# A change to a kernel

A Trainium2 kernel in Tile for eight cores. Each change is traced through the code before it is run; then its result is given, and at the end why.

## The inputs

From the reference program:

~~~python
kernel_name = 'mk_seq_postln_d1_jaxref_r4_db6922'
~~~

The reference program's inputs, by name, type and shape, before any split over the cores:

~~~text
L0_attn_x: bfloat16 [4, 1024, 256]
L0_attn_W_DQ: bfloat16 [256, 64]
L0_attn_W_UQ: bfloat16 [64, 256]
L0_attn_W_QR: bfloat16 [64, 128]
L0_attn_W_DKV: bfloat16 [256, 64]
L0_attn_W_UK: bfloat16 [64, 256]
L0_attn_W_UV: bfloat16 [64, 256]
L0_attn_W_KR: bfloat16 [256, 8]
L0_attn_W_O: bfloat16 [256, 256]
L0_ffn_Wg: bfloat16 [256, 8]
L0_ffn_W1: bfloat16 [8, 256, 512]
L0_ffn_b1: bfloat16 [8, 512]
L0_ffn_W2: bfloat16 [8, 512, 256]
L0_ffn_b2: bfloat16 [8, 256]
~~~

## The kernel

This version passes the check below.

~~~python
import math
import ml_dtypes
import numpy as np
from concourse import bass, mybir
BF = mybir.dt.bfloat16
F32 = mybir.dt.float32
ACTF = mybir.ActivationFunctionType
ALU = mybir.AluOpType
S, D, H, E, F = 1024, 256, 16, 8, 512
NQ = S // 2
EPS = 1e-5
CSC = 1.0 / math.sqrt(24.0)
def input_shard_spec():
    return {"L0_attn_x": (("core_a", "core_b"), None, None)}
def _tables():
    bf = ml_dtypes.bfloat16
    inv = np.repeat(10000.0 ** (-np.arange(0, 8, 2) / 8.0), 2)
    place, krp = np.zeros((128, 4, 128)), np.zeros((128, 128))
    for d in range(8):
        for h in range(H):
            place[h * 8 + d, h // 4, 32 * (h % 4) + 16 + d] = 1.0
        for j in range(4):
            krp[d, 32 * j + 16 + d] = krp[8 + d, 32 * j + 16 + d] = 1.0
    cst = np.concatenate([np.eye(128), place.reshape(128, -1), krp], 1)
    p = np.arange(128)[:, None]
    i = np.arange(64)[None, :]
    tabs = []
    for par in range(2):
        m = np.where(p < 64, i >= p, (i >= p - 64) if par else (i > p - 64)).astype(float)
        cols = [m]
        for c in range(4):
            il = np.arange(64)
            tok = []
            for r in range(2):
                kb = 2 * c + r
                tok += [2 * (64 * kb + il) + par, 2 * (64 * kb + il) + 1 - par]
            ang = np.concatenate(tok)[None] * inv[:, None]
            kt = np.zeros((128, 256))
            kt[0:8], kt[8:16] = np.cos(ang), np.sin(ang)
            aq = (2 * (128 * c + np.arange(128)) + par)[None] * np.tile(inv, 16)[:, None]
            cols += [kt, np.cos(aq), np.sin(aq)]
        tabs.append(np.concatenate(cols, 1))
    return cst.astype(bf), np.stack(tabs).astype(bf)
LAT = {"PE": 200.0, "ACT": 170.0, "DVE": 155.0, "POOL": 160.0, "SP": 1900.0, "IN": 0.0}
class Buf:
    def __init__(self, cls, shape, dtype, name):
        self.cls, self.shape, self.dtype, self.name = (cls,) if isinstance(cls, str) else cls, shape, dtype, name
        self.ops, self.slot, self.tile, self.left = [], None, None, 0
    def __getitem__(self, k):
        return self.tile[k]
class Plan:
    def __init__(self, slots, pools, start):
        self.start, self.slots, self.pools = start, slots, pools
        self.ops, self.lw, self.rd = [], {}, {}
    def buf(self, cls, shape, dtype, name):
        return Buf(cls, shape, dtype, name)
    def op(self, key, alts, r=(), w=(), at=0.0, until=math.inf):
        o = dict(key=key, alts=alts, at=at, until=until, deps=set(), bufs=[], done=None, i=len(self.ops))
        for x in r:
            o["deps"] |= {(p, 1) for p in self.lw.get(x, ())}
        for x in w:
            o["deps"] |= {(p, 1) for p in self.lw.get(x, ())} | {(p, 0) for p in self.rd.get(x, ())}
        for x in w:
            self.lw[x], self.rd[x] = [o["i"]], []
        for x in r:
            self.rd.setdefault(x, []).append(o["i"])
        for x in list(r) + list(w):
            if isinstance(x, Buf) and x not in o["bufs"]:
                o["bufs"].append(x)
                x.left += 1
        self.ops.append(o)
        return o["i"]
    def run(self):
        engs = ("PE", "ACT", "DVE", "POOL", "SP", "IN")
        free = {e: self.start.get(e, 0.0) for e in engs}
        slot_at = {c: [0.0] * n for c, n in self.slots.items()}
        todo = sorted(self.ops, key=lambda o: (o["key"], o["i"]))
        ops, order, t = self.ops, [], 0.0
        def ready(o, eng):
            v = o["at"]
            for p, raw in o["deps"]:
                q = ops[p]
                if q["done"] is None:
                    return None
                v = max(v, q["done"] + (LAT[q["eng"]] if q["eng"] != eng else (130.0 if raw and eng in ("DVE", "ACT", "POOL") else 0.0)))
            for b in o["bufs"]:
                if b.slot is None:
                    v = max(v, min(min(slot_at[c]) for c in b.cls))
            return v
        while todo:
            nxt, placed = math.inf, False
            for o in [o for o in todo if o["until"] <= t]:
                todo.remove(o)
                for b in o["bufs"]:
                    b.left -= 1
                    if b.left == 0 and b.slot is not None:
                        slot_at[b.slot[0]][b.slot[1]] = t
            for o in todo:
                if any(ops[p]["done"] is None for p, _ in o["deps"]):
                    continue
                best = None
                for eng, ns, fn in o["alts"]:
                    v = max(ready(o, eng), free[eng])
                    if v <= t:
                        best = (eng, ns, fn)
                        break
                    nxt = min(nxt, v)
                if best is None:
                    continue
                eng, ns, fn = best
                for b in o["bufs"]:
                    if b.slot is None:
                        b.slot = min(((c, s) for c in b.cls for s in range(len(slot_at[c]))), key=lambda cs: slot_at[cs[0]][cs[1]])
                        slot_at[b.slot[0]][b.slot[1]] = math.inf
                o["eng"], o["start"], o["done"], o["fn"] = eng, t, t + ns, fn
                free[eng] = t + ns
                for b in o["bufs"]:
                    b.left -= 1
                    if b.left == 0:
                        slot_at[b.slot[0]][b.slot[1]] = t + ns + LAT[eng]
                order.append(o)
                todo.remove(o)
                placed = True
                break
            if not placed:
                if nxt is math.inf:
                    raise RuntimeError("no schedule: %s" % todo[0]["key"])
                t = nxt
        self.end = max(o["done"] for o in order)
        for o in order:
            for b in o["bufs"]:
                if b.tile is None:
                    b.tile = self.pools[b.slot[0]].tile(b.shape, b.dtype, tag="%s%d" % b.slot, bufs=1, name=b.name)
            o["fn"]()
def mm(n):
    return max(26.0, n * 0.513 + 2.5)
def act(n):
    return 50 + 0.833 * n
def dv(n, rate=1):
    return (62 + n / rate) / 0.96
def kernel(tc, ins, outs):
    nc = tc.nc
    out = outs[0]
    cst_np, tab_np = _tables()
    cst_d = nc.inline_tensor(cst_np, name="kcst")
    tab_d = nc.inline_tensor(tab_np, name="ktab")
    pid = nc.sync.partition_id()
    par = pid % 2
    x = ins["L0_attn_x"]
    ET = mybir.EngineType
    V_, A_, G_, T_ = nc.vector, nc.scalar, nc.gpsimd, nc.tensor
    with (
        tc.sbuf_pool(name="w", bufs=1) as wp,
        tc.sbuf_pool(name="work", bufs=2) as kp,
        tc.psum_pool(name="ps", bufs=1) as ps_,
        tc.manual_schedule(engines={ET.PE, ET.Activation, ET.DVE, ET.Pool, ET.SP}),
    ):
        def W(shape, name, dt=BF):
            return wp.tile(shape, dt, name=name)
        xo, xh = W([128, 4, D], "xo"), W([128, 4, D], "xh")
        xv = x[0, :, :].rearrange("(t p two) d -> two p t d", two=2, p=128)
        tab = W([128, tab_np.shape[2]], "tab")
        mask = tab[:, 0:64]
        def ld_x(a, b):
            nc.sync.dma_start(out=xo[:, a:b], in_=xv[bass.ds(par, 1), :, a:b, :])
            nc.sync.dma_start(out=xh[:, a:b], in_=xv[bass.ds(1 - par, 1), :, a:b, :])
        ld_x(0, 1)
        nc.sync.dma_start(out=tab[:, 0:576], in_=tab_d[bass.ds(par, 1), :, 0:576])
        cst = W([128, cst_np.shape[1]], "cst")
        ident = cst[:, 0:128]
        placeq = [cst[:, 128 + 128 * g : 256 + 128 * g] for g in range(4)]
        placek = cst[:, 640:768]
        wdq = W([128, 2, 128], "wdq")
        wkv = W([128, 2, 128], "wkv")
        wuv = W([128, 256], "wuv")
        wq = W([128, H, 32], "wq")
        wqr = W([128, 2, 128], "wqr")
        wk = W([128, H, 32], "wk")
        nc.scalar.dma_start(out=cst[:, 0:128], in_=cst_d[:, 0:128])
        zt = W([128, 512], "zt")
        V_.memset(zt[:], 0.0)
        V_.memset(wdq[:, :, 64:128], 0.0)
        V_.memset(wkv[:, :, 0:64], 0.0)
        V_.memset(wqr[64:128], 0.0)
        V_.memset(wq[:], 0.0)
        V_.memset(wk[:], 0.0)
        nc.scalar.dma_start(out=wdq[:, :, 0:64], in_=ins["L0_attn_W_DQ"][:, :].rearrange("(k p) n -> p k n", p=128))
        nc.scalar.dma_start(out=wkv[:, :, 64:128], in_=ins["L0_attn_W_DKV"][:, :].rearrange("(k p) n -> p k n", p=128))
        nc.gpsimd.dma_start(out=wkv[:, :, 0:8], in_=ins["L0_attn_W_KR"][:, :].rearrange("(k p) n -> p k n", p=128))
        nc.gpsimd.dma_start(out=wqr[0:64, 0, :], in_=ins["L0_attn_W_QR"][:, :])
        nc.gpsimd.dma_start(out=wq[0:64, :, 0:16], in_=ins["L0_attn_W_UQ"][:, :].rearrange("c (h d) -> c h d", d=16))
        nc.gpsimd.dma_start(out=wk[64:128, :, 0:16], in_=ins["L0_attn_W_UK"][:, :].rearrange("c (h d) -> c h d", d=16))
        nc.scalar.dma_start(out=cst[:, 128:], in_=cst_d[:, 128:])
        nc.scalar.dma_start(out=wuv[64:128, :], in_=ins["L0_attn_W_UV"][:, :])
        QT = [W([128, 4, 128], "QT%d" % t) for t in range(4)]
        KT = [W([128, 4, 256], "KT%d" % c) for c in range(4)]
        V = [W([128, 2, H, 17], "V%d" % c) for c in range(4)]
        G_.memset(wuv[0:64, :], 0.0)
        fixed = {"PZ": [W([128, 2, 512], "PZ%d" % i) for i in range(6)], "csK": [W([128, 256], "csK%d" % i) for i in range(2)]}
        for i in range(2):
            V_.memset(fixed["csK"][i][0:64], 0.0)
        for c in range(4):
            G_.memset(V[c][:, :, :, 16:17], 1.0)
        for i in range(6):
            G_.memset(fixed["PZ"][i][:, :, 0:64], 0.0)
        wo = W([128, 2, D], "wo")
        wg = W([128, 2, E], "wg")
        b1r = W([32, 128], "b1r")
        b2s = W([128, D], "b2s")
        w1 = [W([128, 2, 2, F], "w1_%d" % i) for i in range(4)]
        w2 = [W([128, 2, 4, D], "w2_%d" % i) for i in range(4)]
        ld_x(1, 2)
        nc.sync.dma_start(out=tab[:, 576:], in_=tab_d[bass.ds(par, 1), :, 576:])
        ld_x(2, 4)
        nc.sync.dma_start(out=wo[:], in_=ins["L0_attn_W_O"][:, :].rearrange("(k p) n -> p k n", p=128))
        nc.sync.dma_start(out=wg[:], in_=ins["L0_ffn_Wg"][:, :].rearrange("(k p) n -> p k n", p=128))
        nc.sync.dma_start(out=b1r[:], in_=ins["L0_ffn_b1"][:, :].rearrange("e (t p) -> (e t) p", p=128))
        G_.memset(b2s[:], 0.0)
        nc.sync.dma_start(out=b2s[0:8, :], in_=ins["L0_ffn_b2"][:, :])
        for i in range(4):
            e = 2 * i
            nc.sync.dma_start(out=w1[i][:], in_=ins["L0_ffn_W1"][e : e + 2, :, :].rearrange("e (k p) f -> p e k f", p=128))
            nc.sync.dma_start(out=w2[i][:], in_=ins["L0_ffn_W2"][e : e + 2, :, :].rearrange("e (k p) f -> p e k f", p=128))
        iota8 = W([128, 8], "iota8", F32)
        for e in range(E):
            G_.memset(iota8[:, e : e + 1], float(e))
        nhalf = W([128, 1], "nhalf", F32)
        G_.memset(nhalf[:], -0.5)
        pbp = [W([128, 128], "pbp%d" % t) for t in range(4)]
        for t in range(4):
            G_.memset(pbp[t][:], 0.0)
        slots = {"xsc": 2, "xP": 2, "xPT": 2, "PZ": 6, "csK": 2, "S": 1, "O": 1, "Y": 1, "M": 2}
        for nm, n in (("P", 8), ("xT", 2), ("csQ", 2), ("r1", 2), ("rk", 2), ("rq", 2), ("hs", 6)):
            slots[nm] = n
        for nm, n in (("at", 2), ("aT", 2), ("sml", 8), ("pT", 2)):
            slots[nm] = n
        class Fixed:
            def tile(self, shape, dtype, tag, bufs, name):
                return fixed[tag[:-1]][int(tag[-1])]
        pools = {c: (ps_ if c in ("S", "O", "Y", "M") else Fixed() if c in fixed else kp) for c in slots}
        slots["ix"] = 2
        pools["ix"] = kp
        cur = [Plan(slots, pools, {"POOL": 6500.0, "DVE": 2200.0, "ACT": 3600.0})]
        def op(*a, **k):
            return cur[0].op(*a, **k)
        def buf(*a):
            return cur[0].buf(*a)
        def pe(key, ns, fn, r=(), w=(), at=0.0):
            return op(key, [("PE", ns, fn)], r, w, at)
        def dve(key, ns, fn, r=(), w=(), at=0.0):
            return op(key, [("DVE", ns, fn)], r, w, at)
        def land(name, ns):
            op(-1, [("IN", 0.0, lambda: None)], (), [name], at=ns)
        for nm, ns in (("id", 3600), ("wdq", 4300), ("x0", 4800), ("wkv", 4700), ("wqr", 4600), ("tab0", 5600), ("wq", 5400), ("wk", 6200)):
            land(nm, ns)
        for nm, ns in (("place", 6000), ("wuv", 6000), ("x1", 7200), ("tab1", 8500), ("x2", 9500), ("x3", 9500), ("wo", 10500), ("wg", 10500)):
            land(nm, ns)
        for nm, ns in (("b1r", 11000), ("b2", 11500)):
            land(nm, ns)
        for i in range(4):
            land("w1_%d" % i, 14000 + 3200 * i)
            land("w2_%d" % i, 15600 + 3200 * i)
        wu = buf("Y", [128, 512], F32, "wu")
        for i in range(9):
            pe(-1000, 427, lambda: T_.matmul(wu[:], zt[:, 0:128], zt[:], start=True, stop=True), [], [wu], at=700)
        for i in range(120):
            op(
                1e9,
                [("PE", mm(256), lambda: T_.matmul(wu[:, 0:256], zt[:, 0:128], zt[:, 0:256], start=True, stop=True))],
                [],
                [wu],
                until=17000.0,
            )
        def rot_q():
            V_.tensor_scalar_mul(wqr[0:64, 1, 0::2], wqr[0:64, 0, 1::2], -1.0)
            V_.tensor_copy(wqr[0:64, 1, 1::2], wqr[0:64, 0, 0::2])
        def rot_k():
            V_.tensor_scalar_mul(wkv[:, :, 8:16:2], wkv[:, :, 1:8:2], -1.0)
            V_.tensor_copy(wkv[:, :, 9:16:2], wkv[:, :, 0:8:2])
        def place_k():
            V_.tensor_copy(
                wk[0:16].rearrange("c (g j) d -> c g (j d)", g=4), placek[0:16].unsqueeze(1).to_broadcast([16, 4, 128])
            )
        dve(-1, 160, rot_k, ["wkv"], ["wkv"])
        dve(-1, 160, rot_q, ["wqr"], ["wqr"])
        dve(-1, 200, place_k, ["wk", "place"], ["wk"])
        base = [0, 4, 8, 16, 24]
        def copy_op(key, n, o, i, r, w, first="DVE"):
            alts = [("DVE", dv(n), lambda: V_.tensor_copy(o(), i())), ("ACT", act(n), lambda: A_.copy(o(), i()))]
            op(key, alts if first == "DVE" else alts[::-1], r, w)
        def chunk(c):
            key = 10 * (base[c] - 7) if c else -100
            tb = tab[:, 64 + 512 * c : 64 + 512 * c + 512]
            tk = "tab0" if c == 0 else "tab1"
            xT = [buf("xT", [128, 2, 2, 64], BF, "xT%d" % k) for k in range(2)]
            for k in range(2):
                tp = buf("M", [128, 2, 128], BF, "tp")
                def tr(k=k, tp=tp):
                    for hf, src in ((0, xo), (1, xh)):
                        T_.transpose(tp[:, hf, :], src[:, c, k * 128 : (k + 1) * 128], ident)
                pe(key, 2 * mm(128), tr, ["x%d" % c, "id"], [tp])
                copy_op(
                    key,
                    256,
                    lambda k=k: xT[k][:].rearrange("p r h i -> p h r i"),
                    lambda tp=tp: tp[:].rearrange("p h (r i) -> p h r i", i=64),
                    [tp],
                    [xT[k]],
                )
            def xf(k):
                return xT[k][:].rearrange("p r h i -> p (r h i)")
            cp = buf("M", [128, 256], F32, "cp")
            def f_c():
                for k in range(2):
                    T_.matmul(cp[:], wkv[:, k, :], xf(k), start=k == 0, stop=k == 1)
            pe(key, 2 * mm(256), f_c, [xT[0], xT[1], "wkv"], [cp])
            qc = buf("M", [128, 128], F32, "qc")
            def f_qc():
                for k in range(2):
                    T_.matmul(qc[:].rearrange("p (r i) -> p r i", i=64), wdq[:, k, :], xT[k][:, :, 0, :], start=k == 0, stop=k == 1)
            pe(key, 2 * mm(128), f_qc, [xT[0], xT[1], "wdq"], [qc])
            csK = buf("csK", [128, 256], BF, "csK")
            dve(key, dv(256), lambda: V_.tensor_mul(csK[0:16], cp[0:16], tb[0:16, 0:256]), [cp, tk], [csK])
            copy_op(key, 256, lambda: csK[64:128], lambda: cp[64:128], [cp], ["csk%d" % c, csK], "ACT")
            csQ = buf("csQ", [128, 128], BF, "csQ")
            copy_op(key, 128, lambda: csQ[:], lambda: qc[:], [qc], [csQ])
            qp = buf("M", [128, 2, 128], F32, "qp")
            def f_qr():
                for i in range(2):
                    T_.matmul(qp[:, i], wqr[:, i, :], csQ[:], start=True, stop=True)
            pe(key, 2 * mm(128), f_qr, [csQ, "wqr"], [qp])
            r1 = buf("r1", [128, 2, 128], BF, "r1")
            rq = buf("rq", [128, 128], BF, "rq")
            dve(key, dv(256), lambda: V_.tensor_mul(r1[:], qp[:], tb[:, 256:512].rearrange("p (a b) -> p a b", a=2)), [qp, tk], [r1])
            dve(key, dv(128, 2), lambda: V_.tensor_add(rq[:], r1[:, 0], r1[:, 1]), [r1], [rq])
            for gp in range(2):
                kq = key + gp
                qg = buf("M", [128, 2, 128], F32, "qg")
                def f_q(gp=gp, qg=qg):
                    for i in range(2):
                        g = 2 * gp + i
                        T_.matmul(qg[:, i], wq[:, 4 * g : 4 * g + 4, :].rearrange("c h d -> c (h d)"), csQ[:], start=True, stop=False)
                        T_.matmul(qg[:, i], placeq[g], rq[:], start=False, stop=True)
                pe(kq, 4 * mm(128), f_q, [csQ, rq, "wq", "place"], [qg])
                copy_op(kq, 256, lambda gp=gp: QT[c][:, 2 * gp : 2 * gp + 2, :], lambda qg=qg: qg[:], [qg], ["QT%d.%d" % (c, gp)], "ACT")
                kp_ = buf("M", [128, 2, 256], F32, "kps")
                def f_k(gp=gp, kp_=kp_):
                    for i in range(2):
                        g = 2 * gp + i
                        T_.matmul(kp_[:, i], wk[:, 4 * g : 4 * g + 4, :].rearrange("c h d -> c (h d)"), csK[:], start=True, stop=True)
                pe(kq, 2 * mm(256), f_k, [csK, "wk"], [kp_])
                copy_op(kq, 512, lambda gp=gp: KT[c][:, 2 * gp : 2 * gp + 2, :], lambda kp_=kp_: kp_[:], [kp_], ["KT%d.%d" % (c, gp)])
            vps = buf("M", [128, 2, 256], F32, "vps")
            def f_v():
                for r in range(2):
                    T_.matmul(vps[:, r], csK[:, 128 * r : 128 * r + 128], wuv[:], start=True, stop=True)
            pe(key + 2, 2 * mm(256), f_v, [csK, "wuv"], [vps])
            copy_op(
                key + 2,
                512,
                lambda: V[c][:, :, :, 0:16],
                lambda: vps[:].rearrange("p r (h d) -> p r h d", d=16),
                [vps],
                ["V%d" % c],
            )
        b1t = W([128, 32], "b1t", F32)
        b1p = buf("M", [128, 32], BF, "b1p")
        pe(60, 130, lambda: T_.transpose(b1p[:], b1r[:], cst[0:32, 0:32]), ["b1r", "id"], [b1p])
        dve(60, dv(32), lambda: V_.tensor_copy(b1t[:], b1p[:]), [b1p], ["b1t"])
        ost = {}
        def attention(t):
            n_all = 16 * (2 * t + 2)
            cnt = [0]
            o = buf("O", [128, H, 17], F32, "o_ps")
            ost[t] = o
            full = list(range(2 * t))
            groups = [full[:2]] + ([full[2:]] if t > 1 else [])
            steps = [(g, first, kbs) for first, kbs in enumerate(groups) for g in range(4)]
            for si, (g, later, kbs) in enumerate(steps):
                key = 10 * (base[t] + si)
                if later:
                    segs = [(kb, 128 * i, 128 * i, 0) for i, kb in enumerate(kbs)]
                    lo, hi = 0, 128 * len(kbs)
                else:
                    segs = [(2 * t + 1, 0, 64, 64), (2 * t, 128, 128, 0)] + [(kb, 256 + 128 * i, 256 + 128 * i, 0) for i, kb in enumerate(kbs)]
                    lo, hi = 64, 256 + 128 * len(kbs)
                s = buf("S", [128, 4, 512], F32, "s_ps")
                def qk(s=s, segs=segs, g=g):
                    for kb, p0, c0, q0 in segs:
                        kc = 128 * (kb % 2)
                        for j in range(4):
                            r = slice(32 * j, 32 * j + 32)
                            T_.matmul(
                                s[:, j, c0 : c0 + 128 - q0], KT[kb // 2][r, g, kc : kc + 128], QT[t][r, g, q0:128], start=True, stop=True
                            )
                pe(
                    key,
                    220 + (hi - lo) * 0.513,
                    qk,
                    ["KT%d.%d" % (ck, g // 2) for ck in sorted({kb // 2 for kb, _, _, _ in segs})] + ["QT%d.%d" % (t, g // 2)],
                    [s],
                )
                for hf in range(2):
                    P = buf("P" if later else "PZ", [128, 2, 512], BF, "P")
                    op(
                        key,
                        [
                            (
                                "ACT",
                                act(2 * (hi - lo)),
                                lambda s=s, P=P, hf=hf, lo=lo, hi=hi: A_.activation(
                                    P[:, :, lo:hi], s[:, 2 * hf : 2 * hf + 2, lo:hi], ACTF.Exp, scale=CSC
                                ),
                            )
                        ],
                        [s],
                        [P],
                    )
                    if not later:
                        def mk(eng, P=P):
                            seg = P[:, :, 64:192].rearrange("p j (a b) -> p j a b", b=64)
                            eng.tensor_mul(seg, seg, mask.unsqueeze(1).unsqueeze(1).to_broadcast([128, 2, 2, 64]))
                        al = [("DVE", dv(256, 2), lambda f=mk: f(V_))]
                        if t:
                            al = [("POOL", 640, lambda f=mk: f(G_))] + al
                        op(key, al, [P, "tab0"], [P])
                    def pv(P=P, segs=segs, g=g, hf=hf):
                        for kb, p0, c0, q0 in segs:
                            for i in range(2):
                                h = 4 * g + 2 * hf + i
                                T_.matmul(
                                    o[:, h, :],
                                    P[:, i, p0 : p0 + 128],
                                    V[kb // 2][:, kb % 2, h, :],
                                    start=cnt[0] == 0,
                                    stop=cnt[0] == n_all - 1,
                                    skip_group_check=True,
                                )
                                cnt[0] += 1
                    pe(key, 27.0 * 2 * len(segs), pv, [P] + ["V%d" % ck for ck in sorted({kb // 2 for kb, _, _, _ in segs})], [o])
        def ln(key, dst, src, r, w, g):
            sm = buf("sml", [128, 16], F32, "lnsm")
            dve(key, dv(256), lambda: V_.bn_stats(sm[:, 0:6], src()), r, [sm])
            dve(key, 75, lambda: V_.bn_aggr(sm[:, 6:8], sm[:, 0:6]), [sm], [sm])
            dve(key, 70, lambda: V_.tensor_scalar_add(sm[:, 8:9], sm[:, 7:8], EPS), [sm], [sm])
            op(key, [("POOL", 460, lambda: G_.tensor_tensor(sm[:, 9:10], sm[:, 8:9], nhalf[:], ALU.pow))], [sm], [sm])
            dve(key, dv(256), lambda: V_.tensor_scalar(dst(), src(), sm[:, 6:7], sm[:, 9:10], ALU.subtract, ALU.mult), [sm] + r, w)
        x1 = [W([128, D], "x1_%d" % t) for t in range(4)]
        x1T = [W([128, 2, n], "x1T%d" % i) for i, n in enumerate((256, 128, 128))]
        pb = [W([128, 8], "pb%d" % t, F32) for t in range(4)]
        acc = [W([128, D], "acc%d" % t, F32) for t in range(4)]
        xT_of = {0: (0, 0), 1: (0, 128), 2: (1, 0), 3: (2, 0)}
        okb = W([128, 4, H], "okb")
        ones = W([128, 128], "ones")
        G_.memset(ones[:], 1.0)
        lim = W([128, 4], "lim", F32)
        G_.iota(lim[:], pattern=[[256, 4]], base=2, channel_multiplier=2, allow_small_or_imprecise_dtypes=True)
        dve(50, 100, lambda: V_.reciprocal(lim[:], lim[:]), [], ["lim"], 16000)
        dve(50, 200, lambda: V_.tensor_scalar_mul(lim[:], lim[:], 5000.0), ["lim"], ["lim"])
        def post(t, routed=True, check=True):
            key = 10 * base[t + 1] - 5
            o = ost[t]
            sm = buf("sml", [128, 72], F32, "sm")
            rd = sm
            at = buf("at", [128, H, 16], BF, "at")
            dve(key, 165, lambda: V_.reciprocal(sm[:, 0:16].unsqueeze(2), o[:, :, 16:17]), [o], [sm])
            dve(
                key,
                dv(256),
                lambda: V_.tensor_mul(at[:], o[:, :, 0:16], sm[:, 0:16].unsqueeze(2).to_broadcast([128, H, 16])),
                [o, sm],
                [at],
            )
            if check:
                dve(key + 1, 80, lambda: V_.tensor_scalar(sm[:, 16:32], sm[:, 0:16], 1e-7, None, ALU.is_ge), [sm], [sm])
                dve(
                    key + 1,
                    80,
                    lambda: V_.scalar_tensor_tensor(okb[:, t, :], sm[:, 0:16], lim[:, t : t + 1], sm[:, 16:32], ALU.is_le, ALU.mult),
                    [sm, "lim"],
                    ["ok%d" % t],
                )
            ap = buf("M", [128, 2, 128], BF, "aT_ps")
            def f_t():
                atf = at[:].rearrange("p h d -> p (h d)")
                for k in range(2):
                    T_.transpose(ap[:, k, :], atf[:, 128 * k : 128 * k + 128], ident)
            pe(key, 2 * mm(128), f_t, [at], [ap])
            aT = buf("aT", [128, 2, 128], BF, "aT")
            copy_op(key, 256, lambda: aT[:], lambda: ap[:], [ap], [aT])
            wps = buf("M", [128, 256], F32, "w_ps")
            def f_wo():
                T_.matmul(wps[:], ident, xo[:, t, :], start=True, stop=False)
                for k in range(2):
                    T_.matmul(wps[:], aT[:, k, :], wo[:, k, :], start=False, stop=k == 1)
            pe(key, 3 * mm(256), f_wo, [aT, "wo"], [wps])
            ln(key, lambda: x1[t][:], lambda: wps[:], [wps], ["x1_%d" % t], None)
            xt = buf("M", [128, 2, 128], BF, "xt_ps")
            def f_xt():
                for k in range(2):
                    T_.transpose(xt[:, k, :], x1[t][:, 128 * k : 128 * k + 128], ident)
            pe(key, 2 * mm(128), f_xt, ["x1_%d" % t], [xt])
            ui, uo = xT_of[t]
            copy_op(key, 256, lambda: x1T[ui][:, :, uo : uo + 128], lambda: xt[:], [xt], ["x1T%d" % t])
            if routed:
                route(t)
        def route(t):
            key = 10 * base[t + 1] - 5
            ui, uo = xT_of[t]
            lps = buf("M", [128, 8], F32, "l_ps")
            def f_l():
                for k in range(2):
                    T_.matmul(lps[:], x1T[ui][:, k, uo : uo + 128], wg[:, k, :], start=k == 0, stop=k == 1)
            key += 2
            pe(key, 60, f_l, ["x1T%d" % t, "wg"], [lps])
            sr = buf("sml", [128, 64], F32, "sr")
            lg, mx, ixf, ex, m1 = (sr_ for sr_ in (slice(0, 8), slice(8, 16), slice(24, 32), slice(32, 40), slice(40, 48)))
            ixb = buf("ix", [128, 8], mybir.dt.uint32, "ixb")
            def f1():
                V_.tensor_copy(sr[:, lg], lps[:])
            def f2():
                V_.max(sr[:, mx], sr[:, lg])
            def f3():
                V_.tensor_scalar_mul(sr[:, 48:49], sr[:, 8:9], -1.0)
            def f4():
                A_.activation(sr[:, ex], sr[:, lg], ACTF.Exp, bias=sr[:, 48:49], accum_out=sr[:, 49:50])
            def f5():
                V_.max_index(ixb[:], sr[:, mx], sr[:, lg])
            def f6():
                V_.tensor_copy(sr[:, ixf], ixb[:])
            def f7():
                V_.tensor_scalar(sr[:, m1], iota8[:], sr[:, 24:25], None, ALU.is_equal)
            def f8():
                V_.scalar_tensor_tensor(sr[:, m1], iota8[:], sr[:, 25:26], sr[:, m1], ALU.is_equal, ALU.add)
            def f9():
                V_.reciprocal(sr[:, 50:51], sr[:, 49:50])
            def f10():
                V_.scalar_tensor_tensor(pb[t][:], sr[:, ex], sr[:, 50:51], sr[:, m1], ALU.mult, ALU.mult)
            def f11():
                V_.tensor_copy(pbp[t][:, 0:8], pb[t][:])
            dve(key, 80, f1, [lps], [sr])
            dve(key, 80, f2, [sr], [sr])
            dve(key, 80, f3, [sr], ["nm%d" % t, sr])
            dve(key, 80, f5, [sr], [ixb])
            op(key, [("ACT", 100, f4)], [sr], [sr])
            dve(key, 80, f6, [ixb], [sr])
            dve(key, 130, f7, [sr], [sr])
            dve(key, 130, f8, [sr], [sr])
            dve(key, 80, f9, [sr], [sr])
            dve(key, 130, f10, [sr], ["pb%d" % t])
            dve(key, 80, f11, ["pb%d" % t], ["pbp%d" % t])
            key += 1
            pt = buf("M", [128, 128], BF, "pt_ps")
            pT = buf("pT", [128, 128], BF, "pT")
            pe(key, mm(128), lambda: T_.transpose(pt[:], pbp[t][:], ident), ["pbp%d" % t], [pt])
            copy_op(key, 128, lambda: pT[:], lambda: pt[:], [pt], [pT])
            bps = buf("M", [128, 256], F32, "b_ps")
            pe(key, mm(256), lambda: T_.matmul(bps[:], pT[:], b2s[:], start=True, stop=True), [pT, "b2"], [bps])
            dve(key, dv(256), lambda: V_.tensor_add(acc[t][:], bps[:], x1[t][:]), [bps, "x1_%d" % t], ["acc%d" % t])
        def moe(ui, tiles, key):
            nt, n = len(tiles), 128 * len(tiles)
            hb = {}
            def first(e):
                for f0 in (0, 2):
                    h = buf(("M", "S") if ui == 2 else "M", [128, 2, n], F32, "h_ps")
                    hs = buf("hs", [128, 2, n], BF, "hs")
                    hb[e, f0] = hs
                    def f_w1(h=h, f0=f0):
                        for i in range(2):
                            for k in range(2):
                                T_.matmul(
                                    h[:, i],
                                    w1[e // 2][:, e % 2, k, 128 * (f0 + i) : 128 * (f0 + i) + 128],
                                    x1T[ui][:, k, :],
                                    start=k == 0,
                                    stop=k == 1,
                                )
                    def ev(is_act, h=h, hs=hs, f0=f0):
                        for i in range(2):
                            b = b1t[:, 4 * e + f0 + i : 4 * e + f0 + i + 1]
                            if is_act:
                                A_.activation(hs[:, i], h[:, i], ACTF.Relu, bias=b)
                            else:
                                V_.tensor_scalar(hs[:, i], h[:, i], b, 0.0, ALU.add, ALU.max)
                    k_ = key + 10 * e
                    pe(k_, 4 * mm(n), f_w1, ["x1T%d" % t for t in tiles] + ["w1_%d" % (e // 2)], [h])
                    op(
                        k_,
                        [("ACT", 2 * act(n), lambda f=ev: f(True)), ("DVE", 2 * dv(n), lambda f=ev: f(False))],
                        [h, "b1t"],
                        [hs],
                    )
            def second(e):
                k_ = key + 10 * e + 1
                for i, t in enumerate(tiles):
                    y = buf(("Y", "S") if ui else "Y", [128, 256], F32, "y_ps")
                    def f_w2(y=y, i=i):
                        for f in range(4):
                            T_.matmul(y[:], hb[e, f // 2 * 2][:, f % 2, 128 * i : 128 * i + 128], w2[e // 2][:, e % 2, f, :], start=f == 0, stop=f == 3)
                    def f_a(y=y, t=t):
                        V_.scalar_tensor_tensor(acc[t][:], y[:], pb[t][:, e : e + 1], acc[t][:], ALU.mult, ALU.add)
                    pe(k_, 4 * mm(256), f_w2, [hb[e, 0], hb[e, 2], "w2_%d" % (e // 2)], [y])
                    dve(k_ - 5, dv(256) + 60, f_a, [y, "pb%d" % t, "acc%d" % t], ["acc%d" % t])
            first(0)
            for e in range(E):
                if e + 1 < E:
                    first(e + 1)
                second(e)
            obs = obt[ui]
            for i, t in enumerate(tiles):
                ln(key + 90, lambda i=i: obs[:, i, :], lambda t=t: acc[t][:], ["acc%d" % t], ["ob%d.%d" % (ui, i)], None)
        unit = ([0, 1], [2], [3])
        obt = [W([128, len(u), 256], "ob%d" % i) for i, u in enumerate(unit)]
        evt = [W([128, 8, len(u) * 256], "ev%d" % i) for i, u in enumerate(unit)]
        evt2 = [W([128, 8, len(u) * 256], "ex%d" % i) for i, u in enumerate(unit)]
        def send(ui, evt=evt):
            tiles, ev_t, obs = unit[ui], evt[ui], obt[ui]
            nt = len(tiles)
            def f():
                with tc.collective(replica_groups=[list(range(8))], shared_outs=[ev_t[:]], sems=1) as cc:
                    (rv,) = cc.sems
                    inc = cc.remote_dma_broadcast_einops(
                        ev_t[:], obs[:].rearrange("p a b -> p (a b)"), remote_sem=rv, repeat="R p f -> S p R f"
                    )
                    cc.wait_inc(rv, inc, acquire=[ev_t[:]])
                for i, t in enumerate(tiles):
                    o = out[:, :, :].rearrange("b (t p two) d -> t p b two d", t=4, p=128, two=2)[t]
                    src = ev_t[:, :, 256 * i : 256 * i + 256].rearrange("p (b two) d -> p b two d", two=2)
                    if nt == 2:
                        for two in range(2):
                            nc.sync.dma_start(out=o[:, :, two], in_=src[:, :, two])
                    elif ui == 2:
                        nc.sync.dma_start(out=o[:, 0:2], in_=src[:, 0:2])
                        nc.scalar.dma_start(out=o[:, 2:4], in_=src[:, 2:4])
                    else:
                        nc.sync.dma_start(out=o, in_=src)
            op(1500 + ui, [("POOL", 1500, f)], ["ob%d.%d" % (ui, i) for i in range(nt)], ["sent%d" % ui])
        mskn, mska = W([128, 2, 128], "mskn"), W([128, 2, 128], "mska", F32)
        def exact_masks():
            m2 = buf("P", [128, 2, 64], BF, "m2")
            mp = buf("M", [128, 128], BF, "mp")
            def f1():
                for i in range(2):
                    V_.tensor_copy(m2[:, i, :], mask)
            def f2():
                V_.memset(mskn[:, 0, :], 1.0)
                V_.memset(mskn[:, 1, :], 0.0)
                V_.tensor_copy(mskn[0:64, 0, :], mp[0:64])
                V_.tensor_copy(mskn[64:128, 1, :], mp[64:128])
                V_.tensor_scalar(mska[:], mskn[:], -1.0, 30000.0, ALU.add, ALU.mult)
            dve(0, 400, f1, [], [m2])
            pe(0, 100, lambda: T_.transpose(mp[:], m2[:].rearrange("p a b -> p (a b)"), ident), [m2], [mp])
            dve(0, 800, f2, [mp], ["mskn"])
        def attention_exact(t):
            nk = 256 * (t + 1)
            o = buf("O", [128, H, 17], F32, "o_ps")
            ost[t] = o
            for h in range(H):
                g, r = h // 4, slice(32 * (h % 4), 32 * (h % 4) + 32)
                s = buf("S", [128, 1024], F32, "s_ps")
                def f_s(s=s, g=g, r=r):
                    for c in range(t + 1):
                        T_.matmul(s[:, 256 * c : 256 * c + 256], QT[t][r, g, :], KT[c][r, g, :], start=True, stop=True)
                pe(0, 600, f_s, [], [s])
                sc = buf("xsc", [128, 1024], F32, "xsc")
                P = buf("xP", [128, 1024], BF, "xP")
                sm = buf("sml", [128, 4], F32, "xm")
                def f_v(s=s, sc=sc, sm=sm):
                    V_.tensor_scalar(sc[:, 0:nk], s[:, 0:nk], 80.0, -80.0, ALU.min, ALU.max)
                    last = sc[:, nk - 256 : nk].rearrange("p (r k) -> p r k", r=2)
                    V_.tensor_mul(last, last, mskn[:])
                    V_.tensor_add(last, last, mska[:])
                    V_.reduce_max(sm[:, 0:1], sc[:, 0:nk], mybir.AxisListType.X)
                    V_.tensor_scalar_mul(sm[:, 1:2], sm[:, 0:1], -CSC)
                dve(0, 3000, f_v, [s, "mskn"], [sc, sm])
                op(
                    0,
                    [("ACT", 900, lambda P=P, sc=sc, sm=sm: A_.activation(P[:, 0:nk], sc[:, 0:nk], ACTF.Exp, scale=CSC, bias=sm[:, 1:2]))],
                    [sc, sm],
                    [P],
                )
                tp = buf("Y", [128, 8, 128], BF, "xtp")
                PT = buf("xPT", [128, 8, 128], BF, "xPT")
                def f_t(P=P, tp=tp):
                    for kb in range(2 * t + 2):
                        T_.transpose(tp[:, kb, :], P[:, 128 * kb : 128 * kb + 128], ident)
                def f_o(PT=PT, h=h):
                    for kb in range(2 * t + 2):
                        T_.matmul(
                            o[:, h, :],
                            PT[:, kb, :],
                            V[kb // 2][:, kb % 2, h, :],
                            start=h == 0 and kb == 0,
                            stop=h == H - 1 and kb == 2 * t + 1,
                            skip_group_check=True,
                        )
                pe(0, 500, f_t, [P], [tp])
                dve(0, 600, lambda PT=PT, tp=tp: V_.tensor_copy(PT[:, 0 : 2 * t + 2], tp[:, 0 : 2 * t + 2]), [tp], [PT])
                pe(0, 250, f_o, [PT], [o])
        for c in range(4):
            chunk(c)
        for t in range(4):
            attention(t)
            post(t)
        moe(0, [0, 1], 1000)
        moe(1, [2], 1200)
        moe(2, [3], 1400)
        for ui in range(3):
            send(ui)
        flag = W([128, 4], "flag", mybir.dt.int32)
        fmine, fall = W([128, 2], "fmine"), W([128, 8, 2], "fall")
        fsm = W([128, 2], "fsm", F32)
        def f_flag():
            V_.tensor_reduce(fsm[:], okb[:].rearrange("p (a t) h -> p a (t h)", a=2), mybir.AxisListType.X, ALU.add)
            V_.tensor_copy(fmine[:], fsm[:])
        def f_send():
            with tc.collective(replica_groups=[list(range(8))], shared_outs=[fall[:]], sems=1) as cc:
                (rv,) = cc.sems
                inc = cc.remote_dma_broadcast_einops(fall[:], fmine[:], remote_sem=rv, repeat="R p f -> S p R f")
                cc.wait_inc(rv, inc, acquire=[fall[:]])
        dve(1390, 250, f_flag, ["ok%d" % t for t in range(4)], ["fmine"])
        op(1390, [("POOL", 1500, f_send)], ["fmine"], ["fsent"])
        op(1390, [("IN", 4500, lambda: None)], ["fsent"], ["fall"])
        fps = buf(("M", "S"), [128, 16], F32, "fps")
        pe(1395, 60, lambda: T_.matmul(fps[:], ones[:], fall[:].rearrange("p r f -> p (r f)"), start=True, stop=True), ["fall"], [fps])
        fs2 = buf("sml", [128, 4], F32, "fs2")
        dve(1395, 130, lambda: V_.reduce_sum(fs2[:, 0:1], fps[:], mybir.AxisListType.X), [fps], [fs2])
        dve(1395, 80, lambda: V_.tensor_scalar(flag[:, 0:1], fs2[:, 0:1], -1.0, 65536.0, ALU.mult, ALU.add), [fs2], ["flag"])
        regs = {}
        def f_load():
            regs["bad"] = nc.values_load(
                flag[0:1, 0:1], min_val=0, max_val=65536, skip_runtime_bounds_check_because="65536 minus a count of at most 65536 ones"
            )
        op(1395, [("IN", 100, f_load)], ["flag"], ["bad"], at=0)
        cur[0].run()
        with tc.If(regs["bad"] > 0):
            cur[0] = Plan(slots, pools, {})
            exact_masks()
            for t in range(4):
                attention_exact(t)
                post(t, check=False)
            moe(0, [0, 1], 1000)
            moe(1, [2], 1200)
            moe(2, [3], 1400)
            for ui in range(3):
                send(ui, evt2)
            cur[0].run()
~~~

## The check

Each version is built for the chip and then run in the instruction-level simulator with its race detector on. The run must end, and the outputs must be finite and agree with the reference within bounds. A version can fail by a data race, a semaphore race, a deadlock, NaN or inf, wrong values, a read of memory that it has not written, or a refusal by the build. The simulator fills memory that was never written with NaN and refuses most reads of bytes that still belong to an earlier tile. Tile gives a tile its slot at its first write; tiles of one tag take their slots in the order in which the code first writes them, while other ready work may be reordered; a deadlock over slots is found when the kernel is built.

## Change 1, to the kernel above

~~~diff
--- before.py
+++ after.py
@@ -49,8 +49,8 @@
     def __getitem__(self, k):
         return self.tile[k]
 class Plan:
-    def __init__(self, slots, pools, start):
-        self.start, self.slots, self.pools = start, slots, pools
+    def __init__(self, slots, pools, late, start):
+        self.start, self.slots, self.pools, self.late = start, slots, pools, late
         self.ops, self.lw, self.rd = [], {}, {}
     def buf(self, cls, shape, dtype, name):
         return Buf(cls, shape, dtype, name)
@@ -73,7 +73,19 @@
     def run(self):
         engs = ("PE", "ACT", "DVE", "POOL", "SP", "IN")
         free = {e: self.start.get(e, 0.0) for e in engs}
-        slot_at = {c: [0.0] * n for c, n in self.slots.items()}
+        slot_at = {c: [math.inf if c in self.late else 0.0] * n for c, n in self.slots.items()}
+        users = {}
+        for o in self.ops:
+            for b in o["bufs"]:
+                for c in b.cls:
+                    users.setdefault(c, set()).add(id(b))
+        def release(b, at):
+            slot_at[b.slot[0]][b.slot[1]] = at
+            for c in b.cls:
+                users[c].discard(id(b))
+                for lc, src in self.late.items():
+                    if src == c and not users[c]:
+                        slot_at[lc] = [at] * self.slots[lc]
         todo = sorted(self.ops, key=lambda o: (o["key"], o["i"]))
         ops, order, t = self.ops, [], 0.0
         def ready(o, eng):
@@ -94,7 +106,7 @@
                 for b in o["bufs"]:
                     b.left -= 1
                     if b.left == 0 and b.slot is not None:
-                        slot_at[b.slot[0]][b.slot[1]] = t
+                        release(b, t)
             for o in todo:
                 if any(ops[p]["done"] is None for p, _ in o["deps"]):
                     continue
@@ -117,7 +129,7 @@
                 for b in o["bufs"]:
                     b.left -= 1
                     if b.left == 0:
-                        slot_at[b.slot[0]][b.slot[1]] = t + ns + LAT[eng]
+                        release(b, t + ns + LAT[eng])
                 order.append(o)
                 todo.remove(o)
                 placed = True
@@ -238,9 +250,20 @@
             def tile(self, shape, dtype, tag, bufs, name):
                 return fixed[tag[:-1]][int(tag[-1])]
         pools = {c: (ps_ if c in ("S", "O", "Y", "M") else Fixed() if c in fixed else kp) for c in slots}
+        slots["T"] = 4
+        tail = {}
+        class Tail:
+            def tile(self, shape, dtype, tag, bufs, name):
+                if "t" not in tail:
+                    tail["t"] = ps_.tile([128, 4, 512], F32, tag="S0", bufs=1, name="tail")
+                n = math.prod(shape[1:])
+                v = tail["t"][:, int(tag[-1]), 0:n]
+                return v.rearrange("p (a b) -> p a b", a=shape[1]) if len(shape) == 3 else v
+        pools["T"] = Tail()
         slots["ix"] = 2
         pools["ix"] = kp
-        cur = [Plan(slots, pools, {"POOL": 6500.0, "DVE": 2200.0, "ACT": 3600.0})]
+        late = {"T": "S"}
+        cur = [Plan(slots, pools, late, {"POOL": 6500.0, "DVE": 2200.0, "ACT": 3600.0})]
         def op(*a, **k):
             return cur[0].op(*a, **k)
         def buf(*a):
@@ -562,7 +585,7 @@
             hb = {}
             def first(e):
                 for f0 in (0, 2):
-                    h = buf(("M", "S") if ui == 2 else "M", [128, 2, n], F32, "h_ps")
+                    h = buf(("M", "T") if ui == 2 else "M", [128, 2, n], F32, "h_ps")
                     hs = buf("hs", [128, 2, n], BF, "hs")
                     hb[e, f0] = hs
                     def f_w1(h=h, f0=f0):
@@ -593,7 +616,7 @@
             def second(e):
                 k_ = key + 10 * e + 1
                 for i, t in enumerate(tiles):
-                    y = buf(("Y", "S") if ui else "Y", [128, 256], F32, "y_ps")
+                    y = buf(("Y", "T") if ui == 2 else "Y", [128, 256], F32, "y_ps")
                     def f_w2(y=y, i=i):
                         for f in range(4):
                             T_.matmul(y[:], hb[e, f // 2 * 2][:, f % 2, 128 * i : 128 * i + 128], w2[e // 2][:, e % 2, f, :], start=f == 0, stop=f == 3)
@@ -721,7 +744,7 @@
         dve(1390, 250, f_flag, ["ok%d" % t for t in range(4)], ["fmine"])
         op(1390, [("POOL", 1500, f_send)], ["fmine"], ["fsent"])
         op(1390, [("IN", 4500, lambda: None)], ["fsent"], ["fall"])
-        fps = buf(("M", "S"), [128, 16], F32, "fps")
+        fps = buf("M", [128, 16], F32, "fps")
         pe(1395, 60, lambda: T_.matmul(fps[:], ones[:], fall[:].rearrange("p r f -> p (r f)"), start=True, stop=True), ["fall"], [fps])
         fs2 = buf("sml", [128, 4], F32, "fs2")
         dve(1395, 130, lambda: V_.reduce_sum(fs2[:, 0:1], fps[:], mybir.AxisListType.X), [fps], [fs2])
@@ -734,7 +757,8 @@
         op(1395, [("IN", 100, f_load)], ["flag"], ["bad"], at=0)
         cur[0].run()
         with tc.If(regs["bad"] > 0):
-            cur[0] = Plan(slots, pools, {})
+            tail.clear()
+            cur[0] = Plan(slots, pools, late, {})
             exact_masks()
             for t in range(4):
                 attention_exact(t)
~~~

### Trace

1. The hunks in order.
   - `Plan.__init__` gains `late`.
   - `run` starts the slots of late classes at `math.inf`, builds `users`, and defines `release`.
   - Both places that freed a slot now call `release`.
   - Class `T` is added: four slots, all views of one `[128, 4, 512]` F32 tile on tag `S0`, made by `Tail`.
   - `late = {"T": "S"}` is passed to both plans.
   - `h_ps` of `moe(2)` goes from M/S to M/T. `y_ps` goes from Y/S (ui 1 and 2) to Y for ui 1 and Y/T for ui 2.
   - `fps` goes from M/S to M.
   - `tail.clear()` runs before the second plan.

2. PSUM space. `S0` already held `s_ps`, `[128, 4, 512]` F32 = 8192 bytes, 4 banks. `tail` has the same shape, tag and `bufs=1`, so the tag does not grow. O is 16*17*4 = 1088 bytes, one bank; Y one bank; M two slots of at most 2048 bytes (`kps`). That is 4+1+1+2 = 8 banks, unchanged.

3. Views. The tag is `"%s%d" % b.slot`, so "T0".."T3", and `int(tag[-1])` picks the second index, a 2048-byte row, one bank per view. For `h_ps` with ui 2 the shape is `[128, 2, 128]`: `n` = 256, then `rearrange("p (a b) -> p a b", a=2)`. For `y_ps` the shape is `[128, 256]` and the flat view is returned. Later code uses `h[:, i]` and `y[:]` on these access patterns. Indexing an access pattern already occurs at `tb[0:16, 0:256]` and, with an integer, at `o[:, :, two]`. Each matmul output is at most 256 columns inside one bank, which the Trainium skill's PSUM page requires.

4. Can a T view be written while an `s_ps` tile is still needed? T slots are `inf` until `users["S"]` is empty. `users` counts every Buf with S in `cls`; after this diff those are only the attention `s` buffers. Main plan: 4 + 4 + 8 + 8 = 24 of them. First trip: the first `s` has one QK and two Exp ops, so `left` is 3; after the second Exp `release` discards one id and 23 remain. Middle trip: T stays `inf`. Last trip: the set empties and `slot_at["T"] = [at] * 4` with `at = t + ns + LAT`. No S buffer can come later, so the four slots are not reset while in use. In `order`, all S ops precede the first T op, so `tail` is requested after the last `s_ps`. Tile makes the first write to tag `S0` wait for the release of that last tile, whose Exp reads are its accessors. The stale tile is never touched again.

5. Is reuse of a T slot ordered? All users are accesses to one tile, and Tile tracks read-after-write and write-after-read within it. Example: `T_.matmul(h[:, i], ...)` into bank 0, `A_.activation(hs[:, i], h[:, i], ...)`, then a `y` written into bank 0. The last write overlaps bytes read by ACT in an earlier-emitted instruction, so it gets a wait. The planner's times are estimates and are not relied on. For ACT in bank 0 and PE in bank 1, the PSUM page states that different banks do not collide; same-bank pairs of two engines are serialized inside a tensor.

6. Written bits. `h`: for i = 0, k = 0 has `start`, k = 1 accumulates; then i = 1 starts and clears the bank's bits, after group 0 has finished. `y`: four matmuls, start on f = 0. No second open group shares that bank, since each bank is one T slot. Every element read, 256 columns, was written first; columns 256..511 and any unused bank are not read.

7. `release` details. `users[c]` exists for every `c` of a Buf that has an op. `wu` has class Y: its dropped ops reach `release(b, t)`, which touches Y only, and `late` maps only S. `math.inf` stays the same object through `min` and `max`, so `nxt is math.inf` still works. `slots["T"]` is set before the Plan and `pools["T"]` explicitly.

8. Second plan. `tail.clear()` forces a new tile. Exact S users are 16 heads * 4 tiles = 64 buffers of `[128, 1024]`, 4096 bytes, in `S0`. The first such tile follows the main `tail` on the tag, and the new `tail` follows the 64th. Without the clear an old tile would be used after its successor; the clear closes that.

9. Can the planner get stuck ("no schedule")? The hold-and-wait cycle is: both M slots held by `h` waiting for `hs` (6 slots), `hs` waiting for a `y` slot, `y` waiting for `acc`, `acc` waiting for `bps` in M. For ui 1 the second `y` place is gone. A stick needs, with Y held, 8 evacuated `h` and 2 more waiting: 10 `h` between `x1T2` and `bps`. At 4*mm(128) = 273 ns each plus one `y` at 535 ns, that is about 3.3 us when PE does nothing else.
   The route chain: about 260 for the logits, some ten dependent DVE steps of 210 to 260, the Exp, then transpose and copy, roughly 3.4 us. That is close enough to matter.

10. Competition in step 9. In the main plan `moe(0)` (keys 1000 to 1071) precedes `moe(1)` on PE and for `hs`; its PE work alone is 32*535 = 17 us, and `w1_3` lands at 23600, so `moe(1)` does not get an empty machine. `attention(3)`, keys 160 up, also takes PE and ACT first. `moe(0)` has the same M and Y-only structure before and after. In the exact plan S is nearly always held by key-0 attention while `moe(1)` waits, so the lost alternative was seldom available there. The full schedule cannot be run out by hand; a small build risk stays.

11. `moe(2)` in the same cycle. With M2, T4 and Y, a stick needs 8+2a evacuated and 6-a waiting `h`, at least 14 of 16, against 11 or 12 with the single S slot. It is looser once attention is over. Before that, M and Y still serve it, and the T slots only open later. `fps` on M alone holds a slot for one matmul and one reduce, with nothing behind it.

12. Collectives and sends keep their keys and dependencies, and all cores emit one program, so a different plan order stays equal across cores. `ob`, `ev` and `ex` are not altered.

13. Weighing. No race, unwritten read or illegal operand follows. The riskiest new access is the first T matmul into the old `s_ps` banks, closed by `if src == c and not users[c]` plus tag `S0` with `bufs=1`. What remains is the unproven planner stick for `moe(1)`. A pass is the likely outcome.

Verdict before the run: it passes the check (chance of passing: 85 in 100).

### Result

The version passed the check.

## Why change 1 passed

A near version deadlocked:

~~~text
concourse.bass_interp.DeadlockException: Deadlock detected!
Tile s_ps_2098 (needed by I-2099, InstMatmult from kernel.py::686) is waiting for a slot of tag 'S0' of pool 'ps' (bufs=1); all of that tag's slots are held by tail_1746.
If the tiles on a line above must be live at the same time, raise bufs= for their tag or give some of them another tag.
Core 0, ins I-2101, InstMatmult from kernel.py::675 deadlocked waiting for instruction I-2099, InstMatmult from kernel.py::686 to start in instruction I-2101
Core 0, ins I-2104, InstTensorCopy from kernel.py::671 deadlocked waiting for instruction I-2101, InstMatmult from kernel.py::675 to complete in instruction I-2104
[cut]
~~~

From that version to this one:

~~~diff
--- before.py
+++ after.py
@@ -586,5 +586,5 @@
             def first(e):
                 for f0 in (0, 2):
-                    h = buf(("M", "T"), [128, 2, n], F32, "h_ps")
+                    h = buf(("M", "T") if ui == 2 else "M", [128, 2, n], F32, "h_ps")
                     hs = buf("hs", [128, 2, n], BF, "hs")
                     hb[e, f0] = hs
@@ -617,5 +617,5 @@
                 k_ = key + 10 * e + 1
                 for i, t in enumerate(tiles):
-                    y = buf(("Y", "T"), [128, 256], F32, "y_ps")
+                    y = buf(("Y", "T") if ui == 2 else "Y", [128, 256], F32, "y_ps")
                     def f_w2(y=y, i=i):
                         for f in range(4):
@@ -758,4 +758,5 @@
         cur[0].run()
         with tc.If(regs["bad"] > 0):
+            tail.clear()
             cur[0] = Plan(slots, pools, late, {})
             exact_masks()
~~~

The riskiest place is the second plan, inside `tc.If(regs["bad"] > 0)`. `tail["t"]` is a cache, and `Tail.tile` makes a tile on tag `S0`, `bufs=1`, only `if "t" not in tail`. `attention_exact` needs `S0` first for its `s_ps` tiles, and `moe(2)` needs `T` views only afterwards. `tail.clear()` makes those views come from a new tile, first written after the last exact `s_ps`. The first plan's `tail` then has no accessor in the arm and gives up `S0` before it.

The near version lacks that line. Its message has `s_ps_2098` waiting for `S0`, "held by tail_1746". Counted back from `cur[0].run()` at line 758, line 686 is the matmul of `f_s`, so the waiting tile belongs to the arm and the cached tile is the first plan's. The other two lines that differ only take `T` away from `moe(0)` and `moe(1)`; `moe(2)` still asks for `T` in the arm and would get the same cached tile without the clear. Its later accessors, the arm's `T` views, stand behind that `s_ps` in the code, so its release waits for work that waits for its slot. I-2101, from line 675, is the mask transpose of `exact_masks`; it is reported only as waiting for I-2099 to start.

The deciding rule comes from the code and the message: a tile holds its slot until its last accessor, so a one-slot tag cannot return to an earlier tile after a later one. Inside the first plan, `if src == c and not users[c]` keeps all `T` work after the last `S` buffer.

On a chip. No chip run of this version is shown, and a pass in the simulator leaves that open.

The trace in hindsight. The forecast was right. Step 8 decided it: without the clear "an old tile would be used after its successor", which is the near version's deadlock; step 4 closes the same hazard inside one plan. One remark of step 11 is false: before attention is over M and Y serve nothing of `moe(2)`, because it needs `x1T3` and so all of `attention(3)`. With O at one slot every `S` buffer is released by then, so `T` is open before `moe(2)` starts. The recounts hold: 24 main and 64 exact `S` buffers, 8 banks, 10 × 273 + 535 = 3265 ns, 32 × 535 = 17.1 us. Step 13 names the first `T` matmul as the riskiest access, while the run shows that the reuse across plans is what breaks when its line is missing. Step 10 rested on a guess about how often `S` was free; the pass settles that neither plan raised "no schedule" in this build.

To carry over. When a change caches a tile on a one-slot tag that other tiles also use, check that every scheduling pass drops the cached tile before its first new user of that tag, and that no access to the cached tile follows a later tile of the tag.
